# A change to a kernel

A Trainium2 kernel in Tile for eight cores. Each change is traced through the code before it is run; then its result is given, and at the end why.

## The inputs

From the reference program:

~~~python
kernel_name = 'mk_adaln_ffn_d2_seqx_r4_14c0d7'
~~~

The reference program's inputs, by name, type and shape, before any split over the cores:

~~~text
x: bfloat16 [8, 256, 256]
cond_8: bfloat16 [8, 8]
L0_cond_W_base: bfloat16 [256, 256]
L0_cond_b_base: bfloat16 [256]
L0_cond_As: bfloat16 [8, 16, 256]
L0_cond_Bs: bfloat16 [8, 256, 16]
L0_ffn_ln_g: bfloat16 [256]
L0_ffn_ln_b: bfloat16 [256]
L0_ffn_aw1: bfloat16 [256, 1024]
L0_ffn_ab1: bfloat16 [1024]
L0_ffn_aw2: bfloat16 [1024, 256]
L0_ffn_ab2: bfloat16 [256]
L0_ffn_gate_w: bfloat16 [256, 6]
L0_ffn_gate_b: bfloat16 [6]
L0_ffn_ew1: bfloat16 [6, 256, 512]
L0_ffn_eb1: bfloat16 [6, 512]
L0_ffn_ew2: bfloat16 [6, 512, 256]
L0_ffn_eb2: bfloat16 [6, 256]
L0_ffn_gens: bfloat16 [4, 256, 256]
L0_ffn_gc_w: bfloat16 [512, 1]
L0_ffn_gc_b: bfloat16 [1]
L1_cond_weight: bfloat16 [8, 256, 256]
L1_cond_mask: bfloat16 [256, 256]
L1_cond_bias: bfloat16 [256]
L1_ffn_router_w: bfloat16 [256, 14]
L1_ffn_rms_w: bfloat16 [14, 256]
L1_ffn_w1: bfloat16 [14, 256, 512]
L1_ffn_w2: bfloat16 [14, 512, 256]
L1_ffn_rms_w_s: bfloat16 [2, 256]
L1_ffn_w1_s: bfloat16 [2, 256, 512]
L1_ffn_w2_s: bfloat16 [2, 512, 256]
~~~

## The kernel

This version passes the check below.

~~~python
LOG=[]
import concourse.bass as bass
import concourse.tile as tile
from concourse import mybir
from concourse.masks import make_identity
F32 = mybir.dt.float32
BF = mybir.dt.bfloat16
AF = mybir.ActivationFunctionType
OP = mybir.AluOpType
GROUPS = [list(range(8))]
SQUARINGS = 2
WARM = 16
R177 = 177 ** 0.5
X3 = 2 / 3
X1, X2 = X3 * (1 + R177) / 88, X3 * (1 + R177) / 352
X4, X5 = (-271 + 29 * R177) / (315 * X3), 11 * (-1 + R177) / (1260 * X3)
X6, X7 = 11 * (-9 + R177) / (5040 * X3), (89 - R177) / (5040 * X3 ** 2)
Y2 = (857 - 58 * R177) / 630
ORDER = 'XVHXXXHJXXJBXHXXXJHHXSHHXHXXSHRRXXHNwXwHwHwHHHHHHXHHwNHfHHRXHwRfwwgXHgBHwwXgwwgXXXBwgwBIHgwgwwIgXXwwwwfXRSgRggXXSXRXsBXgRfRsXXRXXefXRLXRXggSXGgsgPRGXgRLggfXgsXXRfgXggsRgPXRggXgegfRfgRgXRLRXPggegsLggfsRgsPegRgePggfssLgOOOgOgeGfesgOOeOLggOeLggfTggTfTfLTggTLTgTLsTeTgggsTGgTgsTeTggfeTTsggegTsTeTxsexgxsaxxxTTTebTaTUTxaxTxxUxTcxTxxxbxUaxaxbTTcUUbUcTaxxTUTxxdTUaxbUUaxcbUabTTaxxxUxbUbUxaTdxacdabUUUdaxxxxxbcxcxbUUdxUxbcxdbxcUaUUxUxdcxUdxcUdbadUaxUcxcbxUUbdcxxUacacbaaUadxUdcUbxxdxbbcaaUxbabdcxbUbcZxdZZxdadxbcxcadacbxdxaZddbZabcacbxxdaYccbdbdcYcccYcddcccddddd'
def input_shard_spec():
    return {
        "x": (("core_a", "core_b", "hbm"), None, None),
        "cond_8": (("core_a", "core_b", "hbm"), None),
        "L0_ffn_gens": (("core_a", "core_b"), None, None),
    }
def kernel(tc, ins, outs):
    nc = tc.nc
    out = outs[0]
    ins = {k: v[:] for k, v in ins.items()}
    from contextlib import ExitStack
    with ExitStack() as ctx:
        cst = ctx.enter_context(tc.sbuf_pool(name="cst", bufs=1))
        wrk = ctx.enter_context(tc.sbuf_pool(name="wrk", bufs=2))
        psH = ctx.enter_context(tc.psum_pool(name="psH", bufs=4))
        psO = ctx.enter_context(tc.psum_pool(name="psO", bufs=4))
        class _P:
            def __init__(q,r,n,bufs): q.r=r;q.n=n;q.b=bufs
            def tile(q,*a,**k):
                i0=nc.next_id(); t=q.r.tile(*a,**k); i1=nc.next_id()
                LOG.append(("tile",q.n,k.get("tag") or k.get("name"),k.get("bufs",q.b),k.get("name"),i0,i1)); return t
        cst=_P(cst,"cst",1); wrk=_P(wrk,"wrk",2); psH=_P(psH,"psH",4); psO=_P(psO,"psO",4)
        psM = psO
        def ct(shape, dt, name):
            return cst.tile(shape, dt, name=name, tag=name)
        ident = ct([128, 128], BF, "ident")
        make_identity(nc, ident[:])
        warm = ct([128, 1], F32, "warm")
        nc.vector.memset(warm[:], 0.0)
        wz = ct([128, 512], BF, "wz")
        nc.vector.memset(wz[:], 0.0)
        wer = ct([128, 1], BF, "wer")
        nc.gpsimd.dma_start(out=wer[:], in_=ins["cond_8"][0].unsqueeze(1).to_broadcast([8, 16]).unsqueeze(2))
        r2 = lambda ap: ap.rearrange("(c p) -> c p", p=128)
        g_sb = ct([128, 2, 256], BF, "g_sb")
        nc.sync.dma_start(out=g_sb[:], in_=ins["L0_ffn_gens"][0].rearrange("(c p) f -> p c f", p=128))
        bs_sb = ct([128, 2, 8, 16], BF, "bs_sb")
        nc.scalar.dma_start(out=bs_sb[:, 0], in_=ins["L0_cond_Bs"][:, 0:128, :].rearrange("e o r -> o e r"))
        nc.sync.dma_start(out=bs_sb[:, 1], in_=ins["L0_cond_Bs"][:, 128:256, :].rearrange("e o r -> o e r"))
        as_sb = ct([128, 256], BF, "as_sb")
        nc.sync.dma_start(out=as_sb[:], in_=ins["L0_cond_As"].rearrange("e r c -> (e r) c"))
        x_sb = ct([128, 2, 256], BF, "x_sb")
        nc.scalar.dma_start(out=x_sb[:], in_=ins["x"][0].rearrange("(c p) f -> p c f", p=128))
        wb_sb = ct([128, 2, 256], BF, "wb_sb")
        nc.sync.dma_start(out=wb_sb[:], in_=ins["L0_cond_W_base"].rearrange("(c p) f -> p c f", p=128))
        nc.scalar.activation(warm[:], warm[:], AF.Gelu)
        rowsA = ct([128, 128], BF, "rowsA")
        nc.vector.memset(rowsA[:], 0.0)
        rowb = ct([128, 1280], BF, "rowb")
        nc.vector.memset(rowb[:], 0.0)
        rowsB = ct([128, 128], BF, "rowsB")
        nc.vector.memset(rowsB[:], 0.0)
        eb2p = ct([128, 256], BF, "eb2p")
        nc.vector.memset(eb2p[:], 0.0)
        wp = ct([128, 2, 128], BF, "wp")
        nc.vector.memset(wp[:], 0.0)
        sel0 = ct([128, 128], BF, "sel0")
        nc.vector.memset(sel0[:], 0.0)
        nc.vector.memset(sel0[0:1, :], 1.0)
        gw = ct([128, 2, 6], BF, "gw")
        nc.gpsimd.dma_start(out=gw[:], in_=ins["L0_ffn_gate_w"].rearrange("(c p) e -> p c e", p=128))
        nc.gpsimd.dma_start(out=rowb[0:1, 1024:1030], in_=ins["L0_ffn_gate_b"].unsqueeze(0))
        nc.gpsimd.dma_start(out=rowsB[0:24, :], in_=ins["L0_ffn_eb1"].rearrange("e (c p) -> (e c) p", p=128))
        nc.gpsimd.dma_start(out=eb2p[0:6, :], in_=ins["L0_ffn_eb2"])
        ab2B = ct([128, 256], BF, "ab2B")
        nc.gpsimd.dma_start(out=ab2B[:], in_=ins["L0_ffn_ab2"].partition_broadcast(128))
        cb = ct([128, 8], BF, "cb")
        nc.gpsimd.dma_start(out=cb[:], in_=ins["cond_8"][0].partition_broadcast(128))
        aw1 = ct([128, 2, 1024], BF, "aw1")
        aw2 = ct([128, 8, 256], BF, "aw2")
        ew1 = [ct([128, 2, 512], BF, f"ew1_{e}") for e in range(6)]
        ew2 = [ct([128, 4, 256], BF, f"ew2_{e}") for e in range(6)]
        lw = ct([128, 8, 2, 256], BF, "lw")
        msk = ct([128, 2, 256], BF, "msk")
        w1 = [ct([128, 2, 512], BF, f"w1_{e}") for e in range(16)]
        w2 = [ct([128, 4, 256], BF, f"w2_{e}") for e in range(16)]
        gcB = ct([128, 2, 256], BF, "gcB")
        gcb = ct([128, 1], BF, "gcb")
        rw = ct([128, 2, 14], BF, "rw")
        late = [(rowsB[24:52, :], ins["L1_ffn_rms_w"].rearrange("e (c p) -> (e c) p", p=128)),
                (rowsB[52:56, :], ins["L1_ffn_rms_w_s"].rearrange("e (c p) -> (e c) p", p=128)),
                (gcB[:].rearrange("p a b -> p (a b)"), ins["L0_ffn_gc_w"].rearrange("p o -> (o p)").partition_broadcast(128)),
                (gcb[:], ins["L0_ffn_gc_b"].partition_broadcast(128)),
                (rowb[0:1, 256:512], ins["L1_cond_bias"].unsqueeze(0)),
                (rw[:], ins["L1_ffn_router_w"].rearrange("(c p) e -> p c e", p=128))]
        tiny = [(rowb[0:1, 0:256], ins["L0_cond_b_base"].unsqueeze(0)),
                (rowsA[0:2, :], r2(ins["L0_ffn_ln_g"])),
                (rowsA[2:4, :], r2(ins["L0_ffn_ln_b"])),
                (rowsA[4:12, :], r2(ins["L0_ffn_ab1"])),
                (rowsA[12:14, :], r2(ins["L0_cond_b_base"]))]
        big = []
        for c in range(2):
            big.append((aw1[:, c], ins["L0_ffn_aw1"][c * 128:(c + 1) * 128, :]))
            if c == 0:
                big += [(d, q, 0) for d, q in tiny]
        for c in range(2):
            big.append((aw2[:, 4 * c:4 * c + 4], ins["L0_ffn_aw2"][c * 512:(c + 1) * 512].rearrange("(c p) d -> p c d", p=128)))
        for e in range(6):
            big.append((ew1[e][:], ins["L0_ffn_ew1"][e].rearrange("(c p) h -> p c h", p=128)))
            big.append((ew2[e][:], ins["L0_ffn_ew2"][e].rearrange("(c p) d -> p c d", p=128)))
            if e == 0:
                big += [(d, q, 0) for d, q in late[0:2]]
            if e == 2:
                big += [(d, q, 0) for d, q in late[2:]]
            if e == 4:
                for g in range(4):
                    big.append((lw[:, 2 * g:2 * g + 2], ins["L1_cond_weight"][2 * g:2 * g + 2].rearrange("g (c p) t -> p g c t", p=128)))
                big.append((msk[:], ins["L1_cond_mask"].rearrange("(c p) t -> p c t", p=128)))
        for e in range(16):
            s1 = ins["L1_ffn_w1_s"][e] if e < 2 else ins["L1_ffn_w1"][e - 2]
            s2 = ins["L1_ffn_w2_s"][e] if e < 2 else ins["L1_ffn_w2"][e - 2]
            big.append((w1[e][:], s1.rearrange("(c p) h -> p c h", p=128)))
            big.append((w2[e][:], s2.rearrange("(c p) d -> p c d", p=128)))
        hist = []
        for n_, (dst, src, *tag) in enumerate(big):
            DEPTH = 2 if len(big) - 32 <= n_ < len(big) - 26 else 4
            i_ = nc.sync.dma_start(out=dst, in_=src)
            if tag:
                continue
            if len(hist) >= DEPTH:
                tc.add_manual_dep(i_.ins, hist[-DEPTH].ins.name, mybir.DependencyInfo(mybir.DependencyClass.Sync, mybir.DependencyReason.DATA), reason="pace")
            hist.append(i_)
        eall = ct([128, 8, 256], BF, "eall")
        rr = ct([128, 8, 64], BF, "rr")
        ev = [ct([128, 8, 256], BF, f"ev{t}") for t in range(2)]
        cc = ctx.enter_context(tc.collective(replica_groups=GROUPS, shared_outs=[eall[:], rr[:], ev[0][:], ev[1][:]], sems=5))
        free_sems = list(cc.sems)
        def gather(dst, src):
            sem = free_sems.pop(0)
            inc = cc.remote_dma_broadcast_einops(dst, src, remote_sem=sem, repeat="R p f -> S p R f")
            cc.wait_inc(sem, inc, acquire=[dst])
        def mm(o, l, r, s, e):
            nc.tensor.matmul(o, lhsT=l, rhs=r, start=s, stop=e)
        def tps(dst, src):
            nc.tensor.transpose(dst, src, ident[:])
        def copy_v(dst, src):
            nc.vector.tensor_copy(dst, src)
        def copy_s(dst, src):
            nc.scalar.copy(dst, src)
        def transpose256(src, name):
            ps = psM.tile([128, 2, 256], BF, name=name, tag="o")
            for c in range(2):
                for m in range(2):
                    tps(ps[:, c, m * 128:(m + 1) * 128], src[:, m, c * 128:(c + 1) * 128])
            return ps
        sc = 2.0 ** -SQUARINGS
        st = [dict(), dict()]
        core = {}
        def ew(name, tag=None, bufs=1):
            return cst.tile([128, 2, 2, 256], BF, name=name, tag=tag or name, bufs=bufs)
        def sst(o, a, s, b):
            nc.vector.scalar_tensor_tensor(out=o, in0=a, scalar=s, in1=b, op0=OP.mult, op1=OP.add)
        A = ew("A")
        V = ew("V")
        Y, W = (ct([128, 2, 256], BF, n) for n in ("Y", "W"))
        B, T2 = (ct([128, 2, 256], F32, n) for n in ("B", "T2"))
        iblk = ct([128, 2, 256], BF, "iblk")
        def prod(X, R, name):
            p_ = []
            for m in range(2):
                p_.append(psH.tile([128, 256], F32, name=f"{name}{m}", tag="h"))
                for k in range(2):
                    mm(p_[m][:], X[:, k, 1, m * 128:(m + 1) * 128], R(k), k == 0, k == 1)
                yield
            return p_
        def twin(X, name):
            pt = []
            for m in range(2):
                pt.append(psM.tile([128, 2, 128], BF, name=f"{name}{m}", tag="o"))
                for c in range(2):
                    tps(pt[m][:, c, :], X[:, m, 0, c * 128:(c + 1) * 128])
                yield
            for m in range(2):
                copy_s(X[:, :, 1, m * 128:(m + 1) * 128], pt[m][:])
                yield
        def t_expm():
            nc.vector.tensor_scalar(out=A[:, :, 0], in0=g_sb[:], scalar1=sc, scalar2=None, op0=OP.mult)
            yield
            yield from twin(A, "ps_gT")
            p_ = yield from prod(A, lambda k: A[:, k, 0, :], "ps_a2")
            a2 = ew("a2")
            copy_s(a2[:, 0, 0, :], p_[0][:])
            yield
            copy_s(a2[:, 1, 0, :], p_[1][:])
            yield
            for m in range(2):
                sst(Y[:, m, :], A[:, m, 0, :], X1 / X2, p_[m][:])
                yield
            yield from twin(a2, "ps_a2T")
            p_ = yield from prod(a2, lambda k: Y[:, k, :], "ps_a4")
            for m in range(2):
                sst(V[:, m, 0, :], a2[:, m, 0, :], X3 / X2, p_[m][:])
                yield
            yield from twin(V, "ps_VT")
            sst(T2[:], A[:, :, 0, :], X5 / X6, a2[:, :, 0, :])
            yield
            for m in range(2):
                sst(W[:, m, :], T2[:, m, :], X6 / (X7 * X2), p_[m][:])
                yield
            p_ = yield from prod(V, lambda k: W[:, k, :], "ps_a8")
            sst(B[:], a2[:, :, 0, :], Y2, A[:, :, 0, :])
            yield
            sst(B[:], V[:, :, 0, :], X4 * X2, B[:])
            yield
            E = ew("E0")
            for m in range(2):
                sst(E[:, m, 0, :], p_[m][:], X7 * X2 * X2, B[:, m, :])
                yield
            yield from twin(E, "ps_ET")
            for s in range(SQUARINGS - 1):
                p_ = yield from prod(E, lambda k: E[:, k, 0, :], f"ps_s{s}")
                nE = ew(f"E{s + 1}")
                for m in range(2):
                    sst(nE[:, m, 0, :], E[:, m, 0, :], 2.0, p_[m][:])
                    yield
                yield from twin(nE, f"ps_E{s}T")
                E = nE
            vch, vtr = core["ch"], core["tr"]
            selL = ct([128, 2, 128], BF, "selL")
            selR = ct([128, 2, 256], BF, "selR")
            q_ = ct([128, 256], F32, "q_")
            nc.vector.tensor_copy(selL[:], E[:].rearrange("p k i (c f) -> p k (i c) f", f=128)[:, :, bass.ds((1 - vtr) * 2 + vch, 1), :].rearrange("p k a f -> p k (a f)"))
            nc.vector.tensor_copy(selR[:], E[:, :, bass.ds(vtr, 1), :].rearrange("p k a f -> p k (a f)"))
            yield
            sst(q_[:], E[:].rearrange("p k i f -> p (k i) f")[:, bass.ds(vch * 2 + vtr, 1), :].rearrange("p a f -> p (a f)"), 2.0,
                iblk[:, bass.ds(vch, 1), :].rearrange("p a f -> p (a f)"))
            yield
            pl_ = psH.tile([128, 256], F32, name="ps_last", tag="h")
            for k in range(2):
                mm(pl_[:], selL[:, k, :], selR[:, k, :], k == 0, k == 1)
            yield
            emine = ct([128, 256], BF, "emine")
            nc.vector.tensor_tensor(out=emine[:], in0=pl_[:], in1=q_[:], op=OP.add)
            yield
            gather(eall[:], emine[:])
            yield
        def t_iblk():
            nc.gpsimd.memset(iblk[:], 0.0)
            yield
            for m in range(2):
                nc.gpsimd.tensor_copy(iblk[:, m, m * 128:(m + 1) * 128], ident[:])
            yield
        def t_rot():
            u = ct([128, 2, 32], BF, "u0")
            nc.vector.tensor_copy(u[:], eall[:, 6:8, bass.ds(core["col"], 32)])
            yield
            for i in (2, 1, 0):
                p_ = psH.tile([128, 2, 32], F32, name=f"ps_r{i}", tag="h")
                for m in range(2):
                    for k in range(2):
                        mm(p_[:, m, :], eall[:, 2 * i + k, m * 128:(m + 1) * 128], u[:, k, :], k == 0, k == 1)
                yield
                u = ct([128, 2, 32], BF, f"u{3 - i}")
                nc.vector.tensor_copy(u[:], p_[:])
                yield
            gather(rr[:], u[:].rearrange("p c f -> p (c f)"))
            yield
        xT = ct([128, 2, 256], BF, "xT")
        weT = ct([128, 2, 256], BF, "weT")
        bsT = ct([128, 256], BF, "bsT")
        wer2 = ct([128, 1], F32, "wer2")
        cpk = ct([128, 16], F32, "cpk")
        cpb = ct([128, 56], F32, "cpb")
        nhalf = ct([128, 1], F32, "nhalf")
        nc.vector.memset(nhalf[:], -0.5)
        mv2 = ct([128, 2, 2], F32, "mv2")
        rstd2 = ct([128, 2], F32, "rstd2")
        py = {}
        def t_res():
            for t in range(2):
                res = ct([128, 256], F32, f"res{t}")
                nc.vector.tensor_tensor(out=res[:], in0=py[t][:], in1=x_sb[:, t, :], op=OP.add)
                st[t]["res"] = res
                yield
        def t_x():
            ps = [psM.tile([128, 256], BF, name=f"ps_xT{c}", tag="o") for c in range(2)]
            for c in range(2):
                for m in range(2):
                    tps(ps[c][:, m * 128:(m + 1) * 128], x_sb[:, m, c * 128:(c + 1) * 128])
            yield
            copy_v(xT[:, 0, :], ps[0][:])
            yield
            copy_s(xT[:, 1, :], ps[1][:])
            yield
        def t_head():
            nc.vector.tensor_scalar(out=wer2[:], in0=wer[:], scalar1=2.0, scalar2=None, op0=OP.mult)
            yield
            ps = psM.tile([128, 2, 128], BF, name="ps_bs", tag="o")
            for c in range(2):
                tps(ps[:, c, :], bs_sb[:, c].rearrange("p e r -> p (e r)"))
            yield
            nc.scalar.mul(bsT[:], ps[:].rearrange("p a b -> p (a b)"), wer2[:])
            yield
            pw_ = [psO.tile([128, 256], F32, name=f"ps_we{c}", tag="o") for c in range(2)]
            for c in range(2):
                for o in range(2):
                    mm(pw_[c][:, o * 128:(o + 1) * 128], wb_sb[:, o, c * 128:(c + 1) * 128], ident[:], o == 0, False)
            yield
            for c in range(2):
                mm(pw_[c][:], as_sb[:, c * 128:(c + 1) * 128], bsT[:], False, True)
            yield
            copy_v(weT[:, 0, :], pw_[0][:])
            yield
            copy_s(weT[:, 1, :], pw_[1][:])
            yield
            z = {}
            for t in range(2):
                ts = slice(t * 128, (t + 1) * 128)
                py[t] = psO.tile([128, 256], F32, name=f"py{t}", tag="o")
                for c in range(2):
                    mm(py[t][:], xT[:, c, ts], weT[:, c, :], c == 0, False)
                mm(py[t][:], sel0[:], rowb[:, 0:256], False, True)
                yield
            for t in range(2):
                bst = wrk.tile([128, 6], F32, name="bst", tag="bst")
                nc.vector.bn_stats(bst[:], py[t][:])
                nc.vector.bn_aggr(mv2[:, t, :], bst[:])
                yield
                nc.vector.tensor_scalar(out=rstd2[:, t:t + 1], in0=mv2[:, t, 1:2], scalar1=1e-5, scalar2=None, op0=OP.add)
                yield
                nc.gpsimd.tensor_tensor(out=rstd2[:, t:t + 1], in0=rstd2[:, t:t + 1], in1=nhalf[:], op=OP.pow)
                yield
            for t in range(2):
                z[t] = wrk.tile([128, 256], BF, name="z", tag="z")
                for c in range(2):
                    nc.vector.tensor_scalar(out=z[t][:, c * 128:(c + 1) * 128], in0=py[t][:, c * 128:(c + 1) * 128], scalar1=mv2[:, t, 0:1], scalar2=rstd2[:, t:t + 1], op0=OP.subtract, op1=OP.mult)
                    yield
                pz = [psM.tile([128, 128], BF, name=f"pz{t}{c}", tag="o") for c in range(2)]
                xn = ct([128, 2, 128], BF, f"xn{t}")
                for c in (0, 1):
                    tps(pz[c][:], z[t][:, c * 128:(c + 1) * 128])
                    yield
                nc.scalar.activation(xn[:, 0, :], pz[0][:], AF.Identity, scale=cpk[:, 0:1], bias=cpk[:, 2:3])
                yield
                nc.vector.tensor_scalar(out=xn[:, 1, :], in0=pz[1][:], scalar1=cpk[:, 1:2], scalar2=cpk[:, 3:4], op0=OP.mult, op1=OP.add)
                st[t]["xn"] = xn
                yield
        cbf = ct([128, 8], F32, "cbf")
        gcbh = ct([128, 1], F32, "gcbh")
        def t_small():
            ps = psM.tile([128, 128], BF, name="ps_rowsA", tag="o")
            tps(ps[:], rowsA[:])
            yield
            copy_v(cpk[:], ps[:, 0:16])
            yield
            ps = psM.tile([128, 128], BF, name="ps_rowsB", tag="o")
            tps(ps[:], rowsB[:])
            yield
            copy_v(cpb[:], ps[:, 0:56])
            yield
            nc.vector.tensor_scalar(out=gcbh[:], in0=gcb[:], scalar1=0.5, scalar2=None, op0=OP.mult)
            yield
        vv = ct([128, 2, 12], BF, "vv")
        kk = ct([128, 3, 6], F32, "kk")
        def hilo(dst, src_f32, n):
            nc.vector.tensor_copy(dst[..., 0:n], src_f32)
            nc.vector.tensor_tensor(out=dst[..., n:2 * n], in0=src_f32, in1=dst[..., 0:n], op=OP.subtract)
        bb = ct([128, 2, 3, 128], BF, "bb")
        def t_bb():
            for c in range(2):
                nc.gpsimd.memset(bb[:, c, 1, :], 1.0)
            yield
            for c in range(2):
                nc.gpsimd.tensor_copy(bb[:, c, 0, :], cpk[:, 12 + c:13 + c].to_broadcast([128, 128]))
                yield
                nc.gpsimd.tensor_copy(bb[:, c, 2, :], cpk[:, 2 + c:3 + c].to_broadcast([128, 128]))
                yield
        def t_router():
            ggf = ct([128, 2, 6], F32, "ggf")
            for c in range(2):
                nc.vector.tensor_scalar(out=ggf[:, c, :], in0=gw[:, c, :], scalar1=cpk[:, c:c + 1], scalar2=None, op0=OP.mult)
            yield
            gg = ct([128, 2, 12], BF, "gg")
            hilo(gg, ggf[:], 6)
            yield
            ps = psM.tile([128, 12], F32, name="ps_u", tag="o")
            for c in range(2):
                mm(ps[:], bs_sb[:, c].rearrange("p e r -> p (e r)"), gg[:, c, :], c == 0, c == 1)
            yield
            uf = ct([128, 6], F32, "uf")
            copy_v(uf[:], ps[:, 0:6])
            nc.vector.tensor_tensor(out=uf[:], in0=uf[:], in1=ps[:, 6:12], op=OP.add)
            yield
            nc.vector.tensor_scalar(out=uf[:], in0=uf[:], scalar1=wer2[:], scalar2=None, op0=OP.mult)
            uu = ct([128, 12], BF, "uu")
            hilo(uu, uf[:], 6)
            yield
            vf = ct([128, 2, 6], F32, "vf")
            ps = psM.tile([128, 2, 12], F32, name="ps_v", tag="o")
            for k in range(2):
                for c in range(2):
                    mm(ps[:, k, :], wb_sb[:, c, k * 128:(k + 1) * 128], gg[:, c, :], c == 0, False)
                mm(ps[:, k, :], as_sb[:, k * 128:(k + 1) * 128], uu[:], False, True)
            yield
            copy_v(vf[:], ps[:, :, 0:6])
            nc.vector.tensor_tensor(out=vf[:], in0=vf[:], in1=ps[:, :, 6:12], op=OP.add)
            yield
            hilo(vv, vf[:], 6)
            yield
            ps = psM.tile([128, 3, 12], F32, name="ps_k", tag="o")
            for j in range(2):
                for c in range(2):
                    mm(ps[:, j, :], bb[:, c, j, :], gg[:, c, :], c == 0, c == 1)
            for c in range(2):
                mm(ps[:, 2, 0:6], bb[:, c, 2, :], gw[:, c, :], c == 0, False)
            mm(ps[:, 2, 0:6], sel0[:], rowb[:, 1024:1030], False, True)
            yield
            copy_v(kk[:], ps[:, :, 0:6])
            nc.vector.tensor_tensor(out=kk[:, 0:2, :], in0=kk[:, 0:2, :], in1=ps[:, 0:2, 6:12], op=OP.add)
            yield
            mv, rstd = mv2, rstd2
            pl = psM.tile([128, 2, 12], F32, name="pl", tag="o")
            for t in range(2):
                for c in range(2):
                    mm(pl[:, t, :], xT[:, c, t * 128:(t + 1) * 128], vv[:, c, :], c == 0, c == 1)
            yield
            bc = lambda ap: ap.unsqueeze(2).to_broadcast([128, 2, 6])
            kb = lambda j: kk[:, j:j + 1, :].to_broadcast([128, 2, 6])
            def tt(o, a, b_, op):
                nc.vector.tensor_tensor(out=o, in0=a, in1=b_, op=op)
            tm2 = ct([128, 2, 6], F32, "ltm2")
            tt(tm2[:], kb(1), bc(mv[:, :, 0]), OP.mult)
            lg = ct([128, 2, 8], F32, "lg0")
            nc.vector.memset(lg[:, :, 6:8], -1e30)
            tt(tm2[:], kb(0), tm2[:], OP.subtract)
            yield
            tmp = ct([128, 2, 6], F32, "ltmp")
            tt(tmp[:], pl[:, :, 0:6], tm2[:], OP.add)
            tt(tmp[:], tmp[:], pl[:, :, 6:12], OP.add)
            yield
            tt(tmp[:], tmp[:], bc(rstd[:]), OP.mult)
            tt(lg[:, :, 0:6], tmp[:], kb(2), OP.add)
            yield
            m8 = ct([128, 2, 8], F32, "m8")
            for t in range(2):
                nc.vector.max(m8[:, t, :], lg[:, t, :])
            yield
            d = ct([128, 2], F32, "d")
            tt(d[:], m8[:, :, 0], m8[:, :, 1], OP.subtract)
            th = ct([128, 2], F32, "th")
            yield
            nc.scalar.activation(th[:], d[:], AF.Tanh, scale=0.5)
            yield
            ge1 = ct([128, 2, 6], F32, "ge1")
            ge2 = ct([128, 2, 6], F32, "ge2")
            tt(ge1[:], lg[:, :, 0:6], bc(m8[:, :, 0]), OP.is_ge)
            tt(ge2[:], lg[:, :, 0:6], bc(m8[:, :, 1]), OP.is_ge)
            yield
            w2_ = ct([128, 2], F32, "w2_")
            nc.vector.tensor_scalar(out=w2_[:], in0=th[:], scalar1=-0.5, scalar2=0.5, op0=OP.mult, op1=OP.add)
            tt(ge1[:], ge1[:], bc(th[:]), OP.mult)
            yield
            wf = ct([128, 2, 6], F32, "wf")
            tt(ge2[:], ge2[:], bc(w2_[:]), OP.mult)
            tt(wf[:], ge1[:], ge2[:], OP.add)
            for t in range(2):
                st[t]["wf"] = wf[:, t, :]
            yield
            copy_v(wp[:, :, 0:6], wf[:])
            yield
            pwT = psM.tile([128, 2, 128], BF, name="pwT", tag="o")
            for t in range(2):
                tps(pwT[:, t, :], wp[:, t, :])
            yield
            wT = ct([128, 2, 128], BF, "wT")
            copy_v(wT[:], pwT[:])
            for t in range(2):
                st[t]["wT"] = wT[:, t, :]
            yield
        ah, macc, hid0, ph, pa, pmo = {}, {}, {}, {}, {}, {}
        for t in range(2):
            ah[t] = ct([128, 8, 128], BF, f"ah{t}")
            macc[t] = ct([128, 256], F32, f"macc{t}")
            st[t]["nb"] = ct([128, 256], BF, f"nb{t}")
        units = [(t, u) for t in range(2) for u in range(2)] + [(t, u) for t in range(2) for u in range(2, 8)]
        def t_f0():
            for t, u in units:
                xn = st[t]["xn"]
                p_ = ph[t, u] = psH.tile([128, 4, 128], F32, name=f"ph{t}{u}", tag="h")
                for j in range(4):
                    for c in range(2):
                        w = aw1[:, c, (u * 4 + j) * 128:(u * 4 + j + 1) * 128] if u < 2 else ew1[u - 2][:, c, j * 128:(j + 1) * 128]
                        mm(p_[:, j, :], w, xn[:, c, :], c == 0, c == 1)
                yield
        def t_g0():
            for t, u in units:
                if u < 2:
                    dst, cols, j0 = ah[t], cpk[:, 4 + u * 4:8 + u * 4], u * 4
                else:
                    dst, cols, j0 = wrk.tile([128, 4, 128], BF, name="hh", tag="hh", bufs=6), cpb[:, (u - 2) * 4:(u - 2) * 4 + 4], 0
                    hid0[t, u] = dst
                for j in range(4):
                    nc.scalar.activation(dst[:, j0 + j, :], ph[t, u][:, j, :], AF.Gelu, bias=cols[:, j:j + 1])
                    yield
        def t_s0():
            for t, u in units:
                S = st[t]
                if u < 2:
                    if u == 0:
                        pa[t] = psO.tile([128, 256], F32, name=f"pa{t}", tag="o")
                    for j in range(4):
                        mm(pa[t][:], ah[t][:, u * 4 + j, :], aw2[:, u * 4 + j, :], u == 0 and j == 0, u == 1 and j == 3)
                    yield
                    continue
                e = u - 2
                po = pmo[t, e] = psO.tile([128, 256], F32, name=f"pmo{t}{e}", tag="o")
                for j in range(4):
                    mm(po[:], hid0[t, u][:, j, :], ew2[e][:, j, :], j == 0, j == 3)
                yield
                if e == 3:
                    pw = pmo[t, 6] = psO.tile([128, 256], F32, name=f"pm{t}", tag="o")
                    mm(pw[:], S["wT"], eb2p[:], True, True)
                    yield
        def t_e0():
            for t, u in units:
                S = st[t]
                if u < 2:
                    if u == 1:
                        S["ab"] = ct([128, 256], F32, f"ab{t}")
                        nc.vector.tensor_tensor(out=S["ab"][:], in0=pa[t][:], in1=ab2B[:], op=OP.add)
                        yield
                    continue
                e = u - 2
                acc = macc[t]
                dst = S["nb"] if e == 5 else acc
                po = pmo[t, e]
                if e == 0:
                    nc.vector.tensor_scalar(out=acc[:], in0=po[:], scalar1=S["wf"][:, 0:1], scalar2=None, op0=OP.mult)
                else:
                    nc.vector.scalar_tensor_tensor(out=dst[:], in0=po[:], scalar=S["wf"][:, e:e + 1], in1=acc[:], op0=OP.mult, op1=OP.add)
                yield
                if e == 3:
                    nc.vector.tensor_tensor(out=acc[:], in0=pmo[t, 6][:], in1=acc[:], op=OP.add)
                    yield
        def t_gate():
            for t in range(2):
                S = st[t]
                ra = ct([128, 256], F32, f"ra{t}")
                nc.gpsimd.tensor_tensor(out=ra[:], in0=S["ab"][:], in1=S["res"][:], op=OP.add)
                S["ra"] = ra
                yield
                la = ct([128, 1], F32, f"la{t}")
                junk = wrk.tile([128, 256], F32, name="laj", tag="laj")
                nc.vector.tensor_tensor_reduce(out=junk[:], in0=S["ab"][:], in1=gcB[:, 0, :], scale=0.5, scalar=gcbh[:], op0=OP.mult, op1=OP.add, accum_out=la[:])
                S["la"] = la
                yield
        wbt = ct([128, 2, 256], BF, "wbt")
        def t_tail(t):
            S = st[t]
            nb = S["nb"]
            pn = psM.tile([128, 2, 128], BF, name=f"pnT{t}", tag="o")
            for c in range(2):
                tps(pn[:, c, :], nb[:, c * 128:(c + 1) * 128])
            yield
            nT = ct([128, 2, 128], BF, f"nT{t}")
            copy_v(nT[:], pn[:])
            yield
            pd = psM.tile([128, 256], F32, name=f"pd{t}", tag="o")
            for c in range(2):
                mm(pd[:], nT[:, c, :], rr[:, :, 32 * c:32 * c + 32], c == 0, c == 1)
            yield
            gl = wrk.tile([128, 1], F32, name="gl", tag="gl")
            gj = wrk.tile([128, 256], F32, name="gj", tag="laj")
            nc.vector.tensor_tensor_reduce(out=gj[:], in0=pd[:], in1=gcB[:, 1, :], scale=0.5, scalar=S["la"][:], op0=OP.mult, op1=OP.add, accum_out=gl[:])
            yield
            th = wrk.tile([128, 1], F32, name="gth", tag="gth")
            nc.scalar.activation(th[:], gl[:], AF.Tanh)
            yield
            df = wrk.tile([128, 256], F32, name="df", tag="df")
            nc.vector.tensor_tensor(out=df[:], in0=pd[:], in1=S["ab"][:], op=OP.subtract)
            yield
            g = wrk.tile([128, 1], F32, name="gg_", tag="gg_")
            nc.vector.tensor_scalar(out=g[:], in0=th[:], scalar1=0.5, scalar2=0.5, op0=OP.mult, op1=OP.add)
            yield
            x1b = wrk.tile([128, 256], BF, name="x1b", tag="x1b")
            nc.vector.scalar_tensor_tensor(out=x1b[:], in0=df[:], scalar=g[:], in1=S["ra"][:], op0=OP.mult, op1=OP.add)
            yield
            px = psM.tile([128, 2, 128], BF, name=f"pxT{t}", tag="o")
            for c in range(2):
                tps(px[:, c, :], x1b[:, c * 128:(c + 1) * 128])
            yield
            x1T = ct([128, 2, 128], BF, f"x1T{t}")
            copy_v(x1T[:], px[:])
            yield
            py = psM.tile([128, 256], F32, name=f"py1{t}", tag="o")
            for c in range(2):
                mm(py[:], x1T[:, c, :], wbt[:, c, :], c == 0, False)
            mm(py[:], sel0[:], rowb[:, 256:512], False, True)
            yield
            junk = wrk.tile([128, 256], BF, name="junk", tag="junk")
            ms = ct([128, 1], F32, f"ms{t}")
            nc.scalar.activation(junk[:], py[:], AF.Square, accum_out=ms[:])
            yield
            nc.vector.tensor_scalar(out=ms[:], in0=ms[:], scalar1=1.0 / 256, scalar2=1.1920929e-07, op0=OP.mult, op1=OP.add)
            yield
            rs = ct([128, 1], F32, f"rs{t}")
            nc.gpsimd.tensor_tensor(out=rs[:], in0=ms[:], in1=nhalf[:], op=OP.pow)
            yield
            z = wrk.tile([128, 256], BF, name="z1", tag="z")
            nc.vector.tensor_scalar(out=z[:], in0=py[:], scalar1=rs[:], scalar2=None, op0=OP.mult)
            yield
            pz = psM.tile([128, 2, 128], BF, name=f"pz1{t}", tag="o")
            for c in range(2):
                tps(pz[:, c, :], z[:, c * 128:(c + 1) * 128])
            yield
            xh = ct([128, 2, 128], BF, f"xh{t}")
            copy_v(xh[:], pz[:])
            S["xh"] = xh
            yield
            x1 = ct([128, 256], F32, f"x1{t}")
            nc.gpsimd.tensor_scalar(out=x1[:], in0=df[:], scalar1=g[:], scalar2=None, op0=OP.mult)
            yield
            nc.gpsimd.tensor_tensor(out=x1[:], in0=x1[:], in1=S["ra"][:], op=OP.add)
            S["x1"] = x1
            yield
            pl = psM.tile([128, 14], F32, name=f"pl1{t}", tag="o")
            for c in range(2):
                mm(pl[:], xh[:, c, :], rw[:, c, :], c == 0, c == 1)
            yield
            sd = wrk.tile([128, 1], F32, name="sd", tag="sd")
            nc.vector.tensor_tensor(out=sd[:], in0=ms[:], in1=rs[:], op=OP.mult)
            yield
            lg = ct([128, 16], F32, f"lg1{t}")
            nc.vector.tensor_scalar(out=lg[:, 0:14], in0=pl[:], scalar1=sd[:], scalar2=None, op0=OP.mult)
            yield
            m8 = wrk.tile([128, 8], F32, name="m81", tag="m8")
            nc.vector.max(m8[:], lg[:, 0:14])
            yield
            copy_v(lg[:, 14:15], m8[:, 1:2])
            yield
            dd = wrk.tile([128, 15], F32, name="dd", tag="dd")
            nc.vector.tensor_scalar(out=dd[:], in0=lg[:, 0:15], scalar1=m8[:, 0:1], scalar2=-0.5, op0=OP.subtract, op1=OP.mult)
            yield
            u = wrk.tile([128, 15], F32, name="u", tag="u")
            nc.scalar.activation(u[:], dd[:], AF.Tanh)
            yield
            den = wrk.tile([128, 15], F32, name="den", tag="den")
            nc.vector.tensor_scalar(out=den[:], in0=u[:], scalar1=1.0, scalar2=None, op0=OP.add)
            yield
            nc.vector.reciprocal(den[:], den[:])
            yield
            num = wrk.tile([128, 15], F32, name="num", tag="num")
            nc.vector.tensor_scalar(out=num[:], in0=u[:], scalar1=-1.0, scalar2=1.0, op0=OP.mult, op1=OP.add)
            yield
            ex = wrk.tile([128, 15], F32, name="ex", tag="ex")
            nc.vector.tensor_tensor(out=ex[:], in0=num[:], in1=den[:], op=OP.mult)
            yield
            zs = wrk.tile([128, 1], F32, name="zs", tag="zs")
            nc.vector.reduce_sum(zs[:], ex[:, 0:14], axis=mybir.AxisListType.X)
            yield
            s1_ = wrk.tile([128, 1], F32, name="s1_", tag="s1_")
            nc.vector.scalar_tensor_tensor(out=s1_[:], in0=zs[:], scalar=1e-9, in1=ex[:, 14:15], op0=OP.mult, op1=OP.add)
            yield
            nc.vector.tensor_scalar(out=s1_[:], in0=s1_[:], scalar1=1.0, scalar2=None, op0=OP.add)
            yield
            nc.vector.reciprocal(s1_[:], s1_[:])
            yield
            mk = wrk.tile([128, 14], F32, name="mk", tag="mk")
            nc.vector.tensor_scalar(out=mk[:], in0=lg[:, 0:14], scalar1=m8[:, 1:2], scalar2=s1_[:], op0=OP.is_ge, op1=OP.mult)
            yield
            wt = ct([128, 14], F32, f"wt{t}")
            nc.vector.tensor_tensor(out=wt[:], in0=mk[:], in1=ex[:, 0:14], op=OP.mult)
            S["wt"] = wt
            yield
        wacc = [ct([128, 2, 256], F32, f"wacc{i}") for i in range(2)]
        tmpw = ct([128, 2, 256], F32, "tmpw")
        def t_lwp():
            nc.gpsimd.tensor_scalar(out=wacc[0][:], in0=lw[:, 0], scalar1=cbf[:, 0:1], scalar2=None, op0=OP.mult)
            yield
            for g in range(1, 3):
                nc.gpsimd.tensor_scalar(out=tmpw[:], in0=lw[:, g], scalar1=cbf[:, g:g + 1], scalar2=None, op0=OP.mult)
                yield
                nc.gpsimd.tensor_tensor(out=wacc[0][:], in0=wacc[0][:], in1=tmpw[:], op=OP.add)
                yield
        def t_lw():
            copy_v(cbf[:], cb[:])
            yield
            nc.vector.tensor_scalar(out=wacc[1][:], in0=lw[:, 3], scalar1=cbf[:, 3:4], scalar2=None, op0=OP.mult)
            yield
            for g in range(4, 8):
                nc.vector.scalar_tensor_tensor(out=wacc[1][:], in0=lw[:, g], scalar=cbf[:, g:g + 1], in1=wacc[1][:], op0=OP.mult, op1=OP.add)
                yield
            nc.vector.tensor_tensor(out=wacc[1][:], in0=wacc[1][:], in1=wacc[0][:], op=OP.add)
            yield
            wbo = ct([128, 2, 256], BF, "wbo")
            nc.vector.tensor_tensor(out=wbo[:], in0=wacc[1][:], in1=msk[:], op=OP.mult)
            yield
            ps = transpose256(wbo, "ps_wbt")
            yield
            copy_s(wbt[:], ps[:])
            yield
        xs, p1, hid1, po1 = {}, {}, {}, {}
        runs = [(t, e) for t in range(2) for e in range(16)]
        def t_xs():
            for t, e in runs:
                k = 52 + e * 2 if e < 2 else 24 + (e - 2) * 2
                xs[t, e] = wrk.tile([128, 2, 128], BF, name="xs", tag="xs", bufs=8)
                xh = st[t]["xh"]
                nc.vector.tensor_scalar(out=xs[t, e][:, 0, :], in0=xh[:, 0, :], scalar1=cpb[:, k:k + 1], scalar2=None, op0=OP.mult)
                yield
                nc.gpsimd.tensor_scalar(out=xs[t, e][:, 1, :], in0=xh[:, 1, :], scalar1=cpb[:, k + 1:k + 2], scalar2=None, op0=OP.mult)
                yield
        def t_f1():
            for t, e in runs:
                p_ = p1[t, e] = psH.tile([128, 4, 128], F32, name=f"p1h{t}{e}", tag="h")
                for j in range(4):
                    for c in range(2):
                        mm(p_[:, j, :], w1[e][:, c, j * 128:(j + 1) * 128], xs[t, e][:, c, :], c == 0, c == 1)
                yield
        def t_g1():
            for t, e in runs:
                hid1[t, e] = wrk.tile([128, 4, 128], BF, name="h1", tag="hh", bufs=6)
                nc.scalar.activation(hid1[t, e][:], p1[t, e][:], AF.Silu)
                yield
        MERGE = 13
        seconds = [(0, 0, 256, e, 0) for e in range(16)] + [(1, 0, 256, e, 0) for e in range(MERGE)]
        seconds += [(1, h * 128, 128, e, h) for h in range(2) for e in range(MERGE, 16)]
        dg = ct([128, 16 - MERGE, 128], BF, "dg")
        wtb = ct([128, 16 - MERGE, 128], BF, "wtb")
        def t_wtb():
            for i in range(16 - MERGE):
                nc.gpsimd.tensor_scalar(out=dg[:, i, :], in0=ident[:], scalar1=st[1]["wt"][:, MERGE - 2 + i:MERGE - 1 + i], scalar2=None, op0=OP.mult)
                yield
            ps = psO.tile([128, 16 - MERGE, 128], F32, name="ps_wtb", tag="o")
            for i in range(16 - MERGE):
                mm(ps[:, i, :], bb[:, 0, 1, :], dg[:, i, :], True, True)
            yield
            copy_v(wtb[:], ps[:])
            yield
        def t_hs():
            for i in range(16 - MERGE):
                hs = hid1[1, MERGE + i]
                nc.gpsimd.tensor_tensor(out=hs[:], in0=hs[:], in1=wtb[:, i:i + 1, :].to_broadcast([128, 4, 128]), op=OP.mult)
                yield
        def t_s1():
            for t, c0, n, e, h in seconds:
                first, last = (e == MERGE, e == 15) if n < 256 else (e != 1, e >= 1)
                if first:
                    po = psO.tile([128, n], F32, name=f"po{t}{e}{h}", tag="o")
                if e:
                    po1[t, e, h] = po
                for j in range(4):
                    mm(po[:], hid1[t, e][:, j, :], w2[e][:, j, c0:c0 + n], first and j == 0, last and j == 3)
                yield
        def t_e1():
            for t, c0, n, e, h in seconds:
                S = st[t]
                cs = slice(c0, c0 + n)
                if e == 0:
                    S["acc"] = ct([128, 256], F32, f"acc{t}")
                if e == 0 or (n < 256 and e < 15):
                    continue
                acc = S["acc"]
                dst = acc[:, cs] if e < 15 else ct([128, n], BF, f"fin{t}{h}")[:]
                if e == 1 or n < 256:
                    nc.vector.tensor_tensor(out=dst, in0=po1[t, e, h][:], in1=(S["x1"] if e == 1 else acc)[:, cs], op=OP.add)
                else:
                    nc.vector.scalar_tensor_tensor(out=dst, in0=po1[t, e, h][:], scalar=S["wt"][:, e - 2:e - 1], in1=acc[:, cs], op0=OP.mult, op1=OP.add)
                yield
                if e == 15:
                    gather(ev[t][:, :, cs], dst)
                    if c0 + n == 256:
                        nc.sync.dma_start(out=out[:, t * 128:(t + 1) * 128, :].rearrange("r p f -> p r f"), in_=ev[t][:])
                    yield
        def t_pid():
            vp = nc.vector.partition_id()
            core["ch"] = vp % 2
            core["tr"] = 1 - (vp + 2) // 8
            core["col"] = vp * 32
            yield
        def t_warm():
            pz_ = psO.tile([128, 512], F32, name="ps_warm", tag="o")
            for n in range(5):
                mm(pz_[:], wz[:, 0:128], wz[:], True, True)
                yield
            pz_ = psO.tile([128, 512], F32, name="ps_warm2", tag="o")
            for n in range(WARM):
                mm(pz_[:, 0:128], wz[:, 0:128], wz[:, 0:128], True, True)
                yield
        threads = {"X": t_expm(), "O": t_rot(), "H": t_head(), "S": t_small(), "R": t_router(), "f": t_f0(), "g": t_g0(),
                   "s": t_s0(), "e": t_e0(), "G": t_gate(), "T": t_tail(0), "U": t_tail(1), "P": t_lwp(), "L": t_lw(), "x": t_xs(),
                   "a": t_f1(), "b": t_g1(), "c": t_s1(), "d": t_e1(), "V": t_pid(), "J": t_x(), "I": t_iblk(), "B": t_bb(), "N": t_res(), "Z": t_wtb(), "Y": t_hs(), "w": t_warm()}
        def go(lab):
            i0=nc.next_id(); LOG.append(("step",lab,i0)); next(threads[lab]); LOG.append(("end",lab,nc.next_id()))
        with tc.manual_schedule(engines={mybir.EngineType.PE, mybir.EngineType.Activation, mybir.EngineType.DVE, mybir.EngineType.Pool}):
            for lab in ORDER:
                go(lab)
~~~

## The check

Each version is built for the chip and then run in the instruction-level simulator with its race detector on. The run must end, and the outputs must be finite and agree with the reference within bounds. A version can fail by a data race, a semaphore race, a deadlock, NaN or inf, wrong values, a read of memory that it has not written, or a refusal by the build. The simulator fills memory that was never written with NaN and refuses most reads of bytes that still belong to an earlier tile. Tile gives a tile its slot at its first write; tiles of one tag take their slots in the order in which the code first writes them, while other ready work may be reordered; a deadlock over slots is found when the kernel is built.

## Change 1, to the kernel above

~~~diff
--- before.py
+++ after.py
@@ -16,7 +16,7 @@
 X4, X5 = (-271 + 29 * R177) / (315 * X3), 11 * (-1 + R177) / (1260 * X3)
 X6, X7 = 11 * (-9 + R177) / (5040 * X3), (89 - R177) / (5040 * X3 ** 2)
 Y2 = (857 - 58 * R177) / 630
-ORDER = 'XVHXXXHJXXJBXHXXXJHHXSHHXHXXSHRRXXHNwXwHwHwHHHHHHXHHwNHfHHRXHwRfwwgXHgBHwwXgwwgXXXBwgwBIHgwgwwIgXXwwwwfXRSgRggXXSXRXsBXgRfRsXXRXXefXRLXRXggSXGgsgPRGXgRLggfXgsXXRfgXggsRgPXRggXgegfRfgRgXRLRXPggegsLggfsRgsPegRgePggfssLgOOOgOgeGfesgOOeOLggOeLggfTggTfTfLTggTLTgTLsTeTgggsTGgTgsTeTggfeTTsggegTsTeTxsexgxsaxxxTTTebTaTUTxaxTxxUxTcxTxxxbxUaxaxbTTcUUbUcTaxxTUTxxdTUaxbUUaxcbUabTTaxxxUxbUbUxaTdxacdabUUUdaxxxxxbcxcxbUUdxUxbcxdbxcUaUUxUxdcxUdxcUdbadUaxUcxcbxUUbdcxxUacacbaaUadxUdcUbxxdxbbcaaUxbabdcxbUbcZxdZZxdadxbcxcadacbxdxaZddbZabcacbxxdaYccbdbdcYcccYcddcccddddd'
+ORDER = 'XXVXXBHXHHJXXJXHHJXXSXHXHHSXHRRHNHXHwHXXNHXwHHHwXXwHHHHwHHfHgXHHgwfwXXXgggXHRwgwgwXwfgXgwXwwwBwRwgwwBwXXgRgwRBBXSRfSXRgXRsRgsegSXfXRXgRgXXGGfgRgIXILgRgXRsXRPfXggRXRsgLXRLXXggXRgfgsgPgggeXfXgXgRgegfggRsLggsfegPLOgsggeRfOsgPsggeOgOLsOePOOfgfgeegOTggfLggTgTLGTTTLgsTsTTeLTesTgTesfTesgTTeTggTxsTggxxxgxxseaeTGTbaxUTxbaxbUxcxTUTxTxTxUTxUxcUaxaUaxbTaUTTUxxxxdbTbxTxTccxUxTxbxaTUTxUTxxabaUUddbcUaxaUUcdUcxdxdbcUbaxcUxxUcdxbUacxUdcbxdaxxbacdxbUxbaUbUxaacddUUxdxcUcxdaxxbUxUcxUUadcbxabxbxUUUxadcdacZZxbcbxxabZadxZxxcaddcxZabbaacbbcdxbdaddcabdYccbdYcdccbYcdcccdddd'
 def input_shard_spec():
     return {
         "x": (("core_a", "core_b", "hbm"), None, None),
~~~

### Trace

1. One hunk replaces the string ORDER. No instruction, shape, pool or index changes. What moves is the issue order on PE, ACT, DVE and Pool, and so the order in which tags "o" (4 slots), "h" (4), "hh" (6) and "xs" (8) are first written, and the order of reads against writes.

2. Are Python names bound before use? H runs 27 steps. J3 precedes H8 (`py[0]`, reads xT), N1 follows H10 and N2 follows H13. The first f comes after H23 and `st[0]["xn"]` is set at H21. The third f, first for t=1, comes after H27. V runs after X2 and is first used at X45. All names are bound.

3. Is cpk written before its readers? S1 and S2 fall before H9, while R1, H20 and B2 come later. S4 (cpb) comes before g13, and cpb is first read at g17. S5 (gcbh) precedes G1 and G2. B5 precedes R7, so bb is full before R9's `ps_k`. These close on order.

4. Router to experts: R20 sets wf before e3, R23 sets wT before s9 (`pw`), and s16 precedes e14. ab0 is at e1 after s2; ab1 is at e2 after s4, before G3. L1 (cbf) precedes P1, P5 precedes L7, and L10 (wbt) precedes T11. I2 precedes X46; X49 gathers eall before O1; O8 gathers rr before T3.

5. Gelu chain: f5 precedes g17, f8 precedes g29, f11 precedes g41, f16 precedes g61. s5 follows g20, s11 follows g40, s18 follows g64. e16 (nb1) precedes U1. Nothing here reads early.

6. Can tag "o" run out? Early on, ps_warm stays live from w1 to w5 and ps_warm2 from w6 to w21. At w1 the live set is a2T's second tile, py0, py1 and warm: four. At H19 it is py1, warm, pz00 and pz01: four, py0 having ended at H17. At X21 it is the first VT tile, pz11, warm2 and the second VT tile: four. No fifth tile is wanted.

7. Middle of "o": s8 has pwT, pmo02 and pmo03; s11 has pm0, pmo04 and pmo05. At T9 ps_wbt, pmo10, pmo11 and px make four; e10, L10 and e11 then release three of them. At c10 pl11 plus three po tiles make four, and d7 comes next. At c22 ps_wtb (Z4) joins the po of c20, c21 and c22: four, since d18 already ended c19's. At c25 four po tiles are live. The limit is met, never exceeded.

8. Tag "h": at X38 ph02, ph03 and two squaring tiles are live: four. At a28 runs 25 to 28 are live, and at a30 runs 27 to 30: four each. `ps_last` and the ps_r tiles meet at most two others.

9. Tail threads: x1 comes right after T17 and x33 after U17, so `st[t]["xh"]` exists. T19 precedes d1, T36 precedes d2, U19 precedes d17 and U36 precedes Z1. For xs, x17 needs a1, x31 needs a8, x41 needs a13 and x63 needs a24; each is earlier. For a, a4 needs x8, a17 needs x34 and a32 needs x64; all are earlier.

10. "hh": b7 needs c1, b21 needs c15, and b32 needs c26; each c comes first. c5 follows b5, c10 follows b10, c18 follows b18, and c29 follows b29. In t=0, d_k reads c_(k+1): d7 follows c8 and d15 follows c16. In t=1, d26 follows c27 and d28 follows c29.

11. Merge: could c30 read an unscaled hid1? Z5 is before Y1; the end reads b30, d25, Y1, c27, c28, b31, d26, Y2, c29, d27, c30, c31, b32, Y3, c32. Each Y follows its b and precedes its c. The closing dddd does both halves and both gathers.

12. Semaphores: gathers fall in the order X49, O8, d16, d30, d32, five pops for `sems=5`, identical on every core. On accumulation, pa and the shared po of e0 and e1 hold one "o" tile each, and two live PSUM tiles never share a bank; the Trainium skill makes `first_mm` clear only its own bank. Interleaving other groups is harmless.

13. No fault found. The riskiest place is slot pressure on "o" at X21 and c22, closed by H26's read of pz10 and by d18. The forecast is that the version passes.

Verdict before the run: it passes the check (chance of passing: 93 in 100).

### Result

The version passed the check.

## Why change 1 passed

A near version read memory that it had not written, or went out of bounds:

~~~text
concourse.bass_interp.WorkerFailure: Worker process crashed during simulation: 1 (exit code 1), 2 (exit code 1), 3 (exit code 1), 4 (exit code 1), 5 (exit code 1), 6 (exit code 1), 7 (exit code 1), 8 (exit code 1)
Worker 1 raised RuntimeError: Attempt to read data for sbuf tensor eall_405 (id: 75) accessed memory that's uninitialized
(The other workers' errors are in this exception's `raised`, and on stderr.)
~~~

From that version to this one:

~~~diff
--- before.py
+++ after.py
@@ -17,5 +17,5 @@
 X6, X7 = 11 * (-9 + R177) / (5040 * X3), (89 - R177) / (5040 * X3 ** 2)
 Y2 = (857 - 58 * R177) / 630
-ORDER = 'XVXXHXXHJJXHJXHHXXXXHSHSRXOHXXHBRXHNHXHwXHwNHHHHXwHHHwwXHHfHHHgXBfXHXXwwgXHgBggSwwRIwwwggBwwgXXRwXXwwfXBSRwwXwwgRsgsRXRXRXRfgXXXeXRXRXRXgXgsgXggRLfRXSXRRRfIXXGgRPfLgggXRgsgXsXgRfgLegggegPgggsPgfRPGePsggLgRgseOOfsgesOggLeOegfgOgsfOLgfeggTLTfOLgTgfgLggTggTgTTgTLseTgsgTTegTGgsTfseTgTTegsTexsgggTegxsxxxaxTbexxTGaUbTaxxcUUTTxcTTTbUxxxxaaUUUUTxTaxxxTxTUTbdabTTTcbTabxxbxcUxxaTdbcxxdUUdcxxUxdcUUxxcabaUbdUUcaxUxdcbUaxcxdxabUdcUabxxbccaxadUUxxUxdxUcaabxxbadxUUbcbUaxUbdabaccxcxdcaUUbxUUabxdbbUxxdxxUdxdaZdcZxbxdaaaxcZbdZcbaZcbdxcxaxxbcbYadccddbdYdccYccccdddcdd'
+ORDER = 'XXVXXBHXHHJXXJXHHJXXSXHXHHSXHRRHNHXHwHXXNHXwHHHwXXwHHHHwHHfHgXHHgwfwXXXgggXHRwgwgwXwfgXgwXwwwBwRwgwwBwXXgRgwRBBXSRfSXRgXRsRgsegSXfXRXgRgXXGGfgRgIXILgRgXRsXRPfXggRXRsgLXRLXXggXRgfgsgPgggeXfXgXgRgegfggRsLggsfegPLOgsggeRfOsgPsggeOgOLsOePOOfgfgeegOTggfLggTgTLGTTTLgsTsTTeLTesTgTesfTesgTTeTggTxsTggxxxgxxseaeTGTbaxUTxbaxbUxcxTUTxTxTxUTxUxcUaxaUaxbTaUTTUxxxxdbTbxTxTccxUxTxbxaTUTxUTxxabaUUddbcUaxaUUcdUcxdxdbcUbaxcUxxUcdxbUacxUdcbxdaxxbacdxbUxbaUbUxaacddUUxdxcUcxdaxxbUxUcxUUadcbxabxbxUUUxadcdacZZxbcbxxabZadxZxxcaddcxZabbaacbbcdxbdaddcabdYccbdYcdccbYcdcccdddd'
 def input_shard_spec():
     return {
~~~

`ORDER` only changes when the generator bodies are traced. The cross-thread order that the near version breaks is the one on `eall`. `t_rot` starts with `nc.vector.tensor_copy(u[:], eall[:, 6:8, bass.ds(core["col"], 32)])`, and the only writer of `eall` is `gather(eall[:], emine[:])`, the 49th and last step of `t_expm`.

By default `cc.wait_inc(sem, inc, acquire=[dst])` executes nothing and holds no engine; it makes this core's later reads and writes of `dst` wait for the count. A read traced before the gather gets no wait and no writer.

In this version 49 X precede the first O (`...sfegPLOgsgge`), so the read waits for the gathered data. The near version starts `XVXXHXXHJJXHJXHHXXXXHSHSRXOH`: 12 X, then O. There the copy read `eall` 37 X steps too early, and the message names it: `eall_405 ... accessed memory that's uninitialized`. The message names the tensor; that the reader is `t_rot`'s first copy follows from the code.

The other orders recount too. O8 comes before T3 reads `rr`, L10 before T11 reads `wbt`, and R20 before e3 reads `wf`. Tag "o" reaches four live tiles at H19, X21 and T9, with its next release already in the order.

On a chip. No chip run of this version is shown, and a pass in the simulator leaves that open.

The trace in hindsight. Step 4 decided it: "X49 gathers eall before O1" recounts to exactly 49 X before the first O, the order that the near version breaks. Step 13 ranked "slot pressure on "o"" as the riskiest place; the near run shows that the `eall` order could break as well. Step 4 left out e9 (`nb0`) before T1, which holds: nine e steps precede the first T. The result settles the slot doubts of steps 6 to 8 for the build, and the scaling order of step 11 in the simulator. No step rested on left-out lines.

To carry over. When only the trace order of generator threads changes, count each producer's steps up to the one that writes or gathers a shared buffer, and check that the consumer's first read comes after it. `acquire=` on a gather protects later reads and writes of the buffer, not earlier ones.
